# A change to a kernel

A Trainium2 kernel in raw Bass. Each change is traced through the code before it is run; then its result is given, and at the end why.

## The inputs

The reference program's inputs, by name, type and shape:

~~~text
L0_attn_x: float32 [8, 512, 128]
L0_attn_Wq: float32 [128, 1024]
L0_attn_bq: float32 [1024]
L0_attn_Wk: float32 [128, 64]
L0_attn_bk: float32 [64]
L0_attn_Wv: float32 [128, 64]
L0_attn_bv: float32 [64]
L0_attn_Wo: float32 [1024, 128]
L0_attn_bo: float32 [128]
L0_ffn_gate_w: float32 [128, 8]
L0_ffn_gate_b: float32 [8]
L0_ffn_w1: float32 [8, 128, 128]
L0_ffn_b1: float32 [8, 128]
L0_ffn_w2: float32 [8, 128, 128]
L0_ffn_b2: float32 [8, 128]
L0_ffn_w3: float32 [8, 128, 128]
L0_ffn_b3: float32 [8, 128]
~~~

## The kernel

This version passes the check below. Parts that the changes do not touch are left out, as marked.

~~~python
from contextlib import ExitStack
import concourse.bass as bass
from concourse import mybir
F32 = mybir.dt.float32
F32R = mybir.dt.float32r
ALU = mybir.AluOpType
ACT = mybir.ActivationFunctionType
AX = mybir.AxisListType
P = 128
EPS = 1e-5
def wait(engine, semaphore, value):
    if isinstance(value, int) and value <= 0:
        return
    engine.wait_ge(semaphore, value)
def at(start, count=1):
    return slice(start, start + count) if isinstance(start, int) else bass.ds(start, count)
def macaron_kernel(nc, x, Wq, bq, Wk, bk, Wv, bv, Wo, bo, gate_w, gate_b, w1, b1, w2, b2, w3, b3, out):
    B, S, D = x.shape
    E = gate_w.shape[1]
    DK = Wk.shape[1]
    H = Wq.shape[1] // DK
    TPB = S // P
    NT = B * TPB
    NCH = H * DK // P
    SLOT = 32
    GROUPS = B // TPB
    QUADS = H // TPB
    HPQ = H // QUADS
    STEPS = HPQ * TPB
    SCALE = float(DK) ** -0.5
    assert D == P and E == 8 and DK == 64 and TPB == 4 and HPQ == 4
    with ExitStack() as ctx:
        def sb(name, shape, dt=F32):
            return ctx.enter_context(nc.sbuf_tensor(name, shape, dt))
        def bank(name):
            return ctx.enter_context(nc.psum_tensor(name, [P, 512], F32))
        def sem(name):
            return ctx.enter_context(nc.semaphore(name))
        xs = sb("xs", [P, NT, D])
        ident = sb("ident", [P, P])
        ones = sb("ones", [P, P])
        whi = sb("whi", [P, 3, E, P], F32R)
        wlo = sb("wlo", [P, 3, E, P], F32R)
        wqhi = sb("wqhi", [P, H * DK], F32R)
        wqlo = sb("wqlo", [P, H * DK], F32R)
        gws = sb("gws", [P, SLOT])
        wks = sb("wks", [P, 2 * DK])
        wvs = sb("wvs", [P, DK])
        wos = sb("wos", [P, NCH, D])
        R_B1, R_B2, R_B3, R_BQ, R_BO, R_BK, ROWS = 0, E, 2 * E, 3 * E, 3 * E + NCH, 3 * E + NCH + 1, 3 * E + NCH + 2
        bcol = sb("bcol", [P, ROWS])
# ... lines 52 to 54 left out
        prio = sb("prio", [P, E])
        stats = sb("stats", [P, NT, 6])
        mean = sb("mean", [P, NT])
        mdif = sb("mdif", [P, NT])
        var = sb("var", [P, NT])
        sq = sb("sq", [P, NT])
# ... lines 61 to 67 stand in the diff
        gst = sb("gst", [P, GROUPS, 4])
        tm = sb("tm", [P, NT])
        indp = sb("indp", [P, NT, SLOT])
        picksT = sb("picksT", [P, 2, B, P])
        indT, wT = (picksT[:, u] for u in range(2))
        t1 = xn[:, :, :, :].rearrange("p u j d -> p u (j d)")
        t2 = sb("t2", [P, 2, S])
        wraw = [picksT[:, 0, :, :].rearrange("p b t -> p (b t)"), picksT[:, 1, :, :].rearrange("p b t -> p (b t)"),
                t2[:, :, :].rearrange("p u s -> p (u s)"), wos[:, :, :].rearrange("p c n -> p (c n)")]
        vacc = sb("vacc", [P, E, B])
# ... lines 78 to 84 stand in the diff
        wp = wb1[:, 3:5, :].rearrange("p u s -> p (u s)").rearrange("p (t e) -> p t e", e=SLOT)
        def small(k):
            return wb1[:, 5 + k // 2, 256 * (k % 2):256 * (k % 2 + 1)].rearrange("p (t e) -> p t e", e=E)
        pt, ta, tb, oh1, oh2, wtok = (small(k) for k in range(6))
        brow = wb1[0:ROWS, 4, 0:P]
        QA = sb("QA", [P, QUADS, HPQ, S], F32R)
# ... lines 91 to 97 left out
        mT = KBn_mT[DK:DK + STEPS, 0:P]
        Vh = sb("Vh", [P, TPB, 3, DK], F32R)
# ... lines 100 to 106 stand in the diff
        xaT = t1[:, 1, :]
# ... lines 108 to 110 left out
        zc = t2[0:HPQ * 16, 0, TPB * DK:TPB * DK + S // 16]
        rc = t2[0:HPQ * 16, 0, TPB * DK + S // 16:TPB * DK + 2 * S // 16]
# ... lines 113 to 128 stand in the diff
        s_id0 = sem("ident_zeroed")
        s_id = sem("ident_ready")
        s_bt = sem("bias_transposed")
        s_bc = sem("bias_columns")
        s_nb3 = sem("negated_b3")
        s_stats = sem("token_stats")
        s_ln = sem("ln_chain")
        s_var = sem("variance_ready")
        s_std = sem("std_ready")
        def ffn_sems(f):
            names = ("xn_done", "xn_transposed", "xnT_ready", "logits_done", "gate_chain", "logits_biased",
# ... lines 140 to 146 stand in the diff
        s_axn = sem("a_xn_done")
        s_x0f, s_x0d = sem("x0_filled"), sem("x0_drained")
        s_x1f, s_x1d = sem("x1_filled"), sem("x1_drained")
        s_khi = sem("k_high")
# ... lines 151 to 155 left out
        s_st, s_exp, s_pv = sem("scoresT_done"), sem("exp_done"), sem("pv_done")
        s_xal = sem("xa_low")
        s_lop, s_lod = sem("exp_low_by_pool"), sem("exp_low_by_dve")
        s_oz = sem("head_taken")
# ... lines 160 to 165 stand in the diff
        def x0_use(b, idx):
            return X0_START + X0_PER_B * b + idx
        def x1_use(b, idx):
            return X1_PER_B * b + idx
        def x0_of_q(b, i, ch):
# ... lines 171 to 182 stand in the diff
            first, last = (isinstance(b, int) and b == e for e in (0, B - 1))
# ... lines 184 to 190 left out
        X1_ALL = X1_PER_B * B
        LAG = 3
# ... lines 193 to 225 left out
        def before(b, i, n, steps):
# ... lines 227 to 232 stand in the diff
                body(b, True, True)
            body(B - 1, True, False)
        @block.sync
# ... lines 236 to 248 stand in the diff
            for j in range(TPB):
                sp.dma_start(gbc[SLOT * j:SLOT * j + E, :], gate_b.rearrange("(e c) -> e c", c=1)).then_inc(s_gb, 16)
            for k, a in enumerate((w1, w2, w3)):
                sp.dma_start(wraw[k].rearrange("p (e o) -> p e o", e=E), a.rearrange("e d o -> d e o")).then_inc(s_wf, 16)
# ... lines 253 to 257 left out
            def weights_out(f):
                s = F[f]
                sp.wait_ge(s["wT_ready"], 2)
# ... lines 261 to 269 stand in the diff
                load_wb(0, 0)
                sp.wait_ge(s["wb_loaded"], 16)
                sp.wait_ge(s["wsum_done"], 1)
# ... lines 273 to 281 left out
            def send_sums(b, i):
# ... lines 283 to 290 left out
                wait(sp, s_rc, g + 1)
                sp.dma_start(rzd[i % 2].rearrange("u h (q r) -> (u h q) r", q=16), rc).then_inc(s_rzd, 16)
                wait(sp, s_rzd, 16 * (g + 1))
# ... lines 294 to 299 stand in the diff
                        if i:
# ... lines 301 to 317 left out
        def _(pool):
# ... lines 319 to 327 left out
            def exp_low(b, i, n):
                N = STEPS * (QUADS * b + i) + n
                pool.wait_ge(s_exp, N + 1)
                pool.tensor_tensor(Pl[:, n % PD, :], PT[:, n % PD, :], Ph[:, n % PD, :].bitcast(F32), ALU.subtract
                                   ).then_inc(s_lop, 1)
# ... lines 333 to 349 stand in the diff
                    pool.wait_ge(s["h2_high"], m + 1)
                    pool.tensor_tensor(h2l[:, e % 2, :], t2[:, e % 2, :], h2h[:, e % 2, :].bitcast(F32), ALU.subtract
                                       ).then_inc(s["h2_ready"], 1)
                def body(b):
                    for e in range(E):
# ... lines 355 to 362 stand in the diff
                def body(b, has_prev, has_next):
                    for i in range(QUADS):
                        for n in range(STEPS):
                            if n % TPB != TPB - 1:
                                exp_low(b, i, n)
                            for stage, arg in side_steps(i, n, has_prev, has_next):
                                if stage == "q_copy":
                                    q_copy(b + arg[0], *arg[1:])
# ... lines 371 to 379 stand in the diff
        @block.tensor
# ... lines 381 to 417 stand in the diff
                        q = b % TPB
                        mm = pe.transpose(banks[b // TPB][:, P * q:P * (q + 1)],
# ... lines 420 to 424 left out
            def experts(f):
# ... lines 426 to 434 left out
                def layer2(e, m):
                    pe.wait_ge(s["h1_ready"], m + 1)
                    wait(pe, s["relu2_done"], m - 1)
                    product(psP[e % 2][:, :], 1, e, h1h[:, e % 2, :], h1l[:, e % 2, :]).then_inc(s["l2_done"], 1)
                def layer3(e, m):
                    pe.wait_ge(s["h2_ready"], m + 1)
# ... lines 441 to 447 stand in the diff
                layer1(0, 0, 0)
# ... lines 449 to 465 left out
            def update(f):
                s = F[f]
                pe.wait_ge(s["v_ready"], 1)
                pe.wait_ge(s["wsum_done"], 1)
# ... lines 470 to 477 stand in the diff
                wait(pe, s_x1d, x1_of_xt(b))
# ... lines 479 to 485 left out
            def v_proj(b):
                wait(pe, s_x0d, x0_of_v(b))
                for j in range(TPB):
                    mm = pe.matmul(X0[:, DK * j:DK * (j + 1)], xaT[:, P * j:P * (j + 1)], wvs[:, :], start=True, stop=True)
                mm.then_inc(s_x0f, 1)
            def q_proj(b, i, ch):
                c = 2 * i + ch
                wait(pe, s_x0d, x0_of_q(b, i, ch))
                if ch == 0:
                    pe.wait_ge(s_xal, b + 1)
                cols = slice(P * c, P * (c + 1))
                pe.matmul(X0[:, :], wqhi[:, cols], XA[:, 0, :], start=True, stop=False)
                pe.matmul(X0[:, :], wqhi[:, cols], XA[:, 1, :], start=False, stop=False)
# ... lines 499 to 506 stand in the diff
# ... lines 507 to 526 left out
            def weigh(b, i, n):
# ... lines 528 to 541 left out
                pe.matmul(ps, vh, Pl[:, n % PD, :], start=False, stop=(t == TPB - 1)).then_inc(s_pv, 1)
# ... lines 543 to 549 stand in the diff
                    mm.then_inc(s_x1f, 1)
            def y_back(b):
                wait(pe, s_x1d, x1_of_yt(b))
                for j in range(TPB):
# ... lines 554 to 571 stand in the diff
                            late = before(b, i, n, LAG) if n >= LAG or i or has_prev else None
# ... lines 573 to 592 left out
                            if late and n:
                                weigh(*late)
# ... lines 595 to 605 stand in the diff
# ... lines 606 to 608 left out
# ... lines 609 to 637 stand in the diff
                    act.copy(wT[:, TPB * g:TPB * (g + 1), :].rearrange("p b t -> p (b t)"), psP[g][:, :]).then_inc(s["wT_ready"], 1)
# ... lines 639 to 698 left out
            def take_head(b, i, h):
                act.wait_ge(s_pv, TPB * (H * b + HPQ * i + h + 1))
                wait(act, s_sc, QUADS * b + i - 1)
                act.copy(OZ[:, HPQ * (i % 2) + h, :], psO[h % 2][:, :]).then_inc(s_oz, 1)
# ... lines 703 to 713 stand in the diff
                        for n in range(STEPS):
# ... lines 715 to 724 left out
                            if n % TPB == LAG and (n > LAG or i or has_prev):
# ... lines 726 to 739 stand in the diff
        def _(dve):
# ... lines 741 to 754 left out
            def ln_link(ins):
                ln_count[0] += 1
                ins.then_inc(s_ln, 1)
                dve.wait_ge(s_ln, ln_count[0])
            def tile_stats(b):
                for j in range(TPB):
# ... lines 761 to 824 stand in the diff
                    dve.wait_ge(s["picks_transposed"], g + 1)
                    dve.tensor_copy(indT[:, TPB * g:TPB * (g + 1), :].rearrange("p b t -> p (b t)"), psS[g][:, :]
                                    ).then_inc(s["indT_ready"], 1)
                dve.wait_ge(s["picks_transposed"], 2 * GROUPS + 1)
                dve.tensor_reduce(wsum[:, :], psX[0][:, 0:NT * E].rearrange("p (t e) -> p e t", e=E), AX.X, ALU.add
# ... lines 830 to 835 stand in the diff
# ... lines 836 to 860 left out
            def update(f):
                s = F[f]
                count = [0]
                def link(ins):
                    count[0] += 1
                    ins.then_inc(s["v_chain"], 1)
                    dve.wait_ge(s["v_chain"], count[0])
# ... lines 868 to 873 left out
                dve.tensor_scalar(vrep[:, :, 0:E], vv[:, 0:1, :].to_broadcast([P, TPB, E]), 0.5, None, ALU.mult
                                  ).then_inc(s["v_ready"], 1)
                dve.wait_ge(s["v_transposed"], 1)
# ... lines 877 to 891 stand in the diff
                    t = at(TPB * b + j)
                    ins = dve.tensor_scalar(xn[:, 0, j, :], xs[:, t, :].rearrange("p o d -> p (o d)"), mean[:, t], rstd[:, t],
# ... lines 894 to 899 left out
            def v_bias(b):
                wait(dve, s_x0f, x0_of_v(b) + 1)
                wait(dve, s_vsw, b)
                dve.tensor_tensor(Vn, X0[:, 0:TPB * DK].rearrange("p (j d) -> p j d", j=TPB),
                                  bvb[:, :].unsqueeze(1).to_broadcast([P, TPB, DK]), ALU.add).then_inc(s_x0d, 1)
            def q_low(b, i, ch, r):
                c = 2 * i + ch
                wait(dve, s_qhi, 2 * (QUADS * b + i) + ch + 1)
                rows = slice(DK * r, DK * (r + 1))
                ins = dve.scalar_tensor_tensor(out=QA[DK:2 * DK, i, 2 * ch + r, :], in0=X0[rows, :],
                                               scalar=bcol[rows, R_BQ + c:R_BQ + c + 1], in1=QA[0:DK, i, 2 * ch + r, :],
                                               op0=ALU.add, op1=ALU.subtract)
                if r == 1:
                    ins.then_inc(s_x0d, 1)
# ... lines 914 to 920 left out
            def switch_keys(b):
                wait(dve, s_st, H * TPB * b)
                wait(dve, s_x0d, x0_of_k(b) + 1)
                dve.tensor_copy(KA[:, :], KAn[:, :])
                dve.tensor_copy(KB[0:DK, :], KBn).then_inc(s_ksw, 1)
# ... lines 926 to 935 left out
            def exp_low(b, i, n):
                g = QUADS * b + i
                dve.wait_ge(s_exp, STEPS * g + n + 1)
                dve.tensor_tensor(Pl[:, n % PD, :], PT[:, n % PD, :], Ph[:, n % PD, :].bitcast(F32), ALU.subtract
                                  ).then_inc(s_lod, 1)
            def reciprocals(b, i):
                g = QUADS * b + i
                wait(dve, s_zc, 16 * HPQ * (g + 1))
                wait(dve, s_rzd, 16 * g)
                dve.reciprocal(rc, zc).then_inc(s_rc, 1)
            def scale(b, i, par):
# ... lines 947 to 955 left out
                if par == 1:
                    ins.then_inc(s_sc, 1)
            def add_y(b):
                wait(dve, s_x1f, x1_of_yt(b) + 1)
# ... lines 960 to 980 stand in the diff
# ... lines 981 to 984 left out
                            for stage, arg in side_steps(i, n, has_prev, has_next):
# ... lines 986 to 1003 left out
                                elif stage == "max_row":
                                    max_turned(nb, ni)
                                    if i == 1 and has_prev:
                                        tile_stats(b - 1)
# ... lines 1008 to 1032 stand in the diff
_INS = ["L0_attn_x", "L0_attn_Wq", "L0_attn_bq", "L0_attn_Wk", "L0_attn_bk", "L0_attn_Wv", "L0_attn_bv", "L0_attn_Wo",
# ... lines 1034 to 1051 left out
~~~

## The check

Each version is built for the chip and then run in the instruction-level simulator with its race detector on. The run must end, and the outputs must be finite and agree with the reference within bounds. A version can fail by a data race, a semaphore race, a deadlock, NaN or inf, wrong values, a read of memory that it has not written, or a refusal by the build. The simulator fills memory that was never written with NaN and refuses most reads of bytes that still belong to an earlier tile.

## Change 1, to the kernel above

~~~diff
--- before.py
+++ after.py
@@ -61,7 +61,6 @@
         std = sb("std", [P, NT])
         rstd = sb("rstd", [P, NT])
         xn = sb("xn", [P, 2, TPB, D])
-        xnT = sb("xnT", [P, B, S])
         wb0 = sb("wb_even", [P, E, S], F32R)
         wb1 = sb("wb_odd", [P, E, S])
         wbs = (wb0[:, :, :].bitcast(F32), wb1[:, :, :])
@@ -78,7 +77,7 @@
         wsum = sb("wsum", [P, E])
         vv = sb("vv", [P, 2, E])
         vrep = sb("vrep", [P, TPB, SLOT])
-        VB = xn[:, 0, :, :]
+        VB = xn[:, 1, :, :]
         wd = nc.dram_tensor("wd", [E, B, TPB, P], F32, kind="Internal").ap()
         prs = wb1[:, 0:GROUPS, :]
         lgs = wb1[:, 2, :]
@@ -100,7 +99,7 @@
         Vl = sb("Vl", [P, TPB, 3, DK], F32R)
         mx = sb("mx", [P, 2, STEPS])
         rzd = nc.dram_tensor("rzd", [2, 2, 2, S], F32, kind="Internal").ap()
-        OT = xnT
+        OT = sb("OT_xnT", [P, NCH, S])
         PT = picksT[:, :, :, :].rearrange("p u b t -> p (u b t)").rearrange("p (n s) -> p n s", s=S)
         PD = 4
         Ph, Pl = wb0[:, 0:PD, :], wb0[:, PD:2 * PD, :]
@@ -113,16 +112,20 @@
         OZ = wb1
         xh = QB[:, 0:2, :, :].rearrange("p u h s -> p (u h) s")
         xl = QB[:, 2:4, :, :].rearrange("p u h s -> p (u h) s")
+        def xnT(f, b):
+            return PT[:, b % PD, :] if f else OT[:, b, :]
         h1h, h1l, h2h, h2l = (QA[:, k, 0:2, :] for k in range(4))
         psS = [bank("psS0"), bank("psS1")]
         psP = [bank("psP0"), bank("psP1")]
         psO = [bank("psO0"), bank("psO1")]
         X0, X1 = psX = [bank("psX0"), bank("psX1")]
+        update_banks = psS + psP + psO
         s_x = [sem(f"x_loaded{b}") for b in range(B)]
         s_wf = sem("split_weights_loaded")
         s_wh = sem("weights_high")
         s_wl = sem("weights_low")
         s_wa = sem("attn_weights_loaded")
+        s_wo = sem("Wo_loaded")
         s_rows = sem("bias_rows_loaded")
         s_gb = sem("gate_bias_loaded")
         s_zero = sem("zeroed")
@@ -140,7 +143,7 @@
                      "gate_exp", "probs_ready", "probs_transposed", "picked", "picks_transposed", "indT_ready",
                      "wT_ready", "wsum_done", "wd_written", "wb_loaded", "l1_done", "l2_done", "l3_done",
                      "relu1_done", "relu2_done", "l3_bank_free", "h1_high", "h1_ready", "h2_high", "h2_ready",
-                     "x_low", "pads_zeroed", "v_chain", "v_ready", "v_transposed",
+                     "x_low", "v_chain", "v_ready", "v_transposed",
                      "VB_ready", "update_done", "x_updated")
             return {n: sem(f"f{f}_{n}") for n in names}
         F = [ffn_sems(0), ffn_sems(1)]
@@ -160,6 +163,8 @@
         s_zc, s_rc, s_rzd, s_rzb = sem("sums_spread"), sem("reciprocals"), sem("reciprocals_written"), sem("reciprocals_back")
         s_sc = sem("quad_scaled")
         s_out = sem("out_written")
+        s_pads = sem("pads_zeroed")
+        s_u, s_uc = sem("update_added"), sem("update_copied")
         block = ctx.enter_context(nc.Block())
         X0_START, X0_PER_B = 6, 10
         X1_PER_B = 7
@@ -171,12 +176,12 @@
             if i >= 2:
                 return x0_use(b, 2 * (i - 2) + ch)
             if isinstance(b, int) and b == 0:
-                return 2 + 2 * i + ch
+                return 1 + 3 * i + ch
             return x0_use(b - 1, 6 + 2 * i + ch)
         def x0_of_k(b):
             return 0 if isinstance(b, int) and b == 0 else x0_use(b - 1, 4)
         def x0_of_v(b):
-            return 1 if isinstance(b, int) and b == 0 else x0_use(b - 1, 5)
+            return 3 if isinstance(b, int) and b == 0 else x0_use(b - 1, 5)
         def x1_of_xt(b):
             return 0 if isinstance(b, int) and b == 0 else x1_use(b - 1, 3)
         def x1_of_mt(b, i):
@@ -227,6 +232,21 @@
             if n >= steps:
                 return b, i, n - steps
             return (b, i - 1, n - steps + STEPS) if i else (b - 1, QUADS - 1, n - steps + STEPS)
+        def gate_steps(f):
+            part = [("stats", b) for b in range(TPB)]
+            if f == 0:
+                return (part + [("moments", 0), ("root", 0)] + [("turn", b) for b in range(TPB)] +
+                        [("stats", b) for b in range(TPB, B)] + [("moments", 1), ("root", 1)] +
+                        [("turn", TPB), ("turn", TPB + 1), ("weights", 0), ("bias", 0), ("turn", TPB + 2),
+                         ("turn", TPB + 3), ("exp", 0), ("weights", 1), ("bias", 1), ("exp", 1),
+                         ("weights", 2), ("probs", 0), ("probs", 1), ("choose", (0, GROUPS))])
+            return ([("moments", 4), ("end_exp_low", None), ("root", 4), ("end_weigh", None), ("end_head", None)] +
+                    [("turn", 0), ("out", (0, 1, 2)), ("turn", 1), ("turn", 2), ("reciprocals", None)] +
+                    [("turn", b) for b in range(3, B - 1)] +
+                    [("bias", 0), ("scale", 0), ("scale", 1), ("out", (3,)), ("exp", 0), ("y_bias", None), ("probs", 0), ("y_back", None), ("add_y", None),
+                     ("stats", B - 1), ("moments", 5), ("root", 5), ("turn", B - 1), ("choose", (0, 1)),
+                     ("bias", 1), ("exp", 1), ("probs", 1), ("choose", (1, 2))])
+        PARTS = [slice(0, NT // 2), slice(NT // 2, NT), slice(0, TPB), slice(TPB, NT), slice(0, NT - TPB), slice(NT - TPB, NT)]
         def bodies(engine, body):
             body(0, False, True)
             with engine.Fori(1, B - 1) as b:
@@ -236,13 +256,14 @@
         def _(sp):
             def load_x(b):
                 sp.dma_start(xs[:, TPB * b:TPB * (b + 1), :], x[b].rearrange("(j p) d -> p j d", p=P)).then_inc(s_x[b], 16)
-            load_x(0)
+            for b in range(TPB):
+                load_x(b)
             for r, a in ((R_B1, b1), (R_B2, b2), (R_B3, b3), (R_BQ, bq.rearrange("(c p) -> c p", p=P)),
                          (R_BO, bo.rearrange("(c p) -> c p", p=P))):
                 sp.dma_start(brow[r:r + a.shape[0], :], a).then_inc(s_rows, 16)
             for c in range(2):
                 sp.dma_start(brow[R_BK:R_BK + 1, DK * c:DK * (c + 1)], bk.rearrange("(c p) -> c p", p=DK)).then_inc(s_rows, 16)
-            for b in range(1, B):
+            for b in range(TPB, B):
                 load_x(b)
             sp.wait_ge(s_zero, 3)
             sp.dma_start(gws[:, 0:E], gate_w).then_inc(s_gb, 16)
@@ -261,9 +282,6 @@
                 for j in range(TPB):
                     sp.dma_start(wd[:, :, j, :], wT[SLOT * j:SLOT * j + E, :, :]).then_inc(s["wd_written"], 16)
                 sp.wait_ge(s["wd_written"], 16 * TPB)
-                if f == 0:
-                    sp.wait_ge(s_wl, 4)
-                    sp.dma_start(wos[:, :, :], Wo.rearrange("(c p) n -> p c n", p=P)).then_inc(s_wa, 16)
                 def load_wb(b, slot):
                     sp.dma_start(wbs[slot], wd[:, b, :, :].rearrange("e j p -> e (j p)").partition_broadcast(P)
                                  ).then_inc(s["wb_loaded"], 16)
@@ -294,6 +312,8 @@
                 for par in range(2):
                     sp.dma_start(rzb[DK * par:DK * (par + 1), :, :], rzd[i % 2, par].partition_broadcast(DK)).then_inc(s_rzb, 16)
             def attention():
+                sp.wait_ge(s_wl, 4)
+                sp.dma_start(wos[:, :, :], Wo.rearrange("(c p) n -> p c n", p=P)).then_inc(s_wo, 16)
                 place_max_row(0, 0)
                 def body(b, has_prev, has_next):
                     for i in range(QUADS):
@@ -333,17 +353,26 @@
             def xa_low(b):
                 wait(pool, s_x1d, x1_of_xt(b) + 1)
                 pool.tensor_tensor(XA[:, 1, :], xaT, XA[:, 0, :].bitcast(F32), ALU.subtract).then_inc(s_xal, 1)
-            def weights_low():
-                for k in range(4):
-                    pool.wait_ge(s_wh, k + 1)
-                    hi, lo = (wqhi[:, :], wqlo[:, :]) if k == 3 else (
-                        t[:, k, :, :].rearrange("p e o -> p (e o)") for t in (whi, wlo))
-                    pool.tensor_tensor(lo, wraw[k], hi.bitcast(F32), ALU.subtract).then_inc(s_wl, 1)
+            def weight_low(k):
+                pool.wait_ge(s_wh, k + 1)
+                hi, lo = (wqhi[:, :], wqlo[:, :]) if k == 3 else (
+                    t[:, k, :, :].rearrange("p e o -> p (e o)") for t in (whi, wlo))
+                pool.tensor_tensor(lo, wraw[k], hi.bitcast(F32), ALU.subtract).then_inc(s_wl, 1)
             def gate(f):
                 s = F[f]
-                for b in range(B):
-                    pool.wait_ge(s["xnT_ready"], b + 1)
-                    pool.tensor_tensor(xl[:, b, :], xnT[:, b, :], xh[:, b, :].bitcast(F32), ALU.subtract).then_inc(s["x_low"], 1)
+                for stage, arg in gate_steps(f):
+                    if stage == "turn":
+                        if f == 1 and arg == B - 1:
+                            pool.wait_ge(s_sc, QUADS * B)
+                            pads()
+                        pool.wait_ge(s["xnT_ready"], arg + 1)
+                        pool.tensor_tensor(xl[:, arg, :], xnT(f, arg), xh[:, arg, :].bitcast(F32), ALU.subtract
+                                           ).then_inc(s["x_low"], 1)
+                    elif stage == "weights":
+                        weight_low(arg)
+            def pads():
+                pool.memset(indp[:, :, :], 0.0)
+                pool.memset(wp, 0.0).then_inc(s_pads, 1)
             def experts(f):
                 s = F[f]
                 def split2(e, m):
@@ -355,8 +384,16 @@
                         split2(e, E * b + e)
                 with pool.Fori(0, B) as b:
                     body(b)
+            def add_update(b):
+                pool.wait_ge(s_uc, b)
+                xb = xs[:, TPB * b:TPB * (b + 1), :].rearrange("p j d -> p (j d)")
+                pool.tensor_tensor(xb, xb, wb1[:, b - 1, :], ALU.add).then_inc(s_u, 1)
             def attention():
+                for b in range(1, B - 2):
+                    add_update(b)
                 xa_low(0)
+                for b in range(B - 2, B):
+                    add_update(b)
                 for i in range(2):
                     for ch in range(2):
                         q_copy(0, i, ch)
@@ -371,9 +408,11 @@
                                 elif stage == "x_low":
                                     xa_low(b + 1)
                 bodies(pool, body)
+            pool.wait_ge(s_bt, 1)
+            pads()
             gate(0)
-            weights_low()
             experts(0)
+            weight_low(3)
             attention()
             gate(1)
             experts(1)
@@ -381,37 +420,52 @@
         def _(pe):
             pe.wait_ge(s_id, 1)
             pe.wait_ge(s_rows, 16 * 7)
-            pe.transpose(psX[0][:, 0:ROWS], brow[:, :], ident[0:ROWS, 0:ROWS]).then_inc(s_bt, 1)
+            pe.transpose(psP[0][:, 0:ROWS], brow[:, :], ident[0:ROWS, 0:ROWS]).then_inc(s_bt, 1)
             def gate(f):
                 s = F[f]
                 def turn_x(b):
                     pe.wait_ge(s["xn_done"], TPB * (b + 1))
                     wait(pe, s["xnT_ready"], b - 1)
                     for j in range(TPB):
-                        mm = pe.transpose(psX[b % 2][:, P * j:P * (j + 1)], xn[:, b % 2, j, :], ident[:, :])
+                        mm = pe.transpose(psS[b % 2][:, P * j:P * (j + 1)], xn[:, b % 2, j, :], ident[:, :])
                     mm.then_inc(s["xn_transposed"], 1)
                 def logits(b):
+                    if f == 0 and b == 0:
+                        pe.wait_ge(s_gb, 16 * (1 + TPB))
                     pe.wait_ge(s["xnT_ready"], b + 1)
                     q = b % TPB
-                    pe.matmul(psO[b // TPB][SLOT * q:SLOT * (q + 1), :], gws[:, :], xnT[:, b, :], start=True, stop=True
+                    pe.matmul(psO[b // TPB][SLOT * q:SLOT * (q + 1), :], gws[:, :], xnT(f, b), start=True, stop=True
                               ).then_inc(s["logits_done"], 1)
+                pending = None
+                for stage, arg in gate_steps(f):
+                    if stage == "turn":
+                        if f == 1 and arg == 0:
+                            pe.wait_ge(s_oz, H * B)
+                        turn_x(arg)
+                        if pending is not None:
+                            logits(pending)
+                        pending = arg
+                    elif pending is not None and stage in ("bias", "weights", "stats", "out", "reciprocals"):
+                        logits(pending)
+                        pending = None
+                    if stage == "probs":
+                        pe.wait_ge(s["probs_ready"], arg + 1)
+                        if f == 1 and arg == 1:
+                            pe.wait_ge(s_x1d, X1_ALL)
+                        for j in range(TPB):
+                            mm = pe.transpose(psX[arg][:, P * j:P * (j + 1)], prs[:, arg, P * j:P * (j + 1)], ident[:, :])
+                        mm.then_inc(s["probs_transposed"], 1)
+                    elif stage == "end_weigh":
+                        for n in range(STEPS - LAG, STEPS):
+                            weigh(B - 1, QUADS - 1, n)
+                    elif stage == "out":
+                        for k in arg:
+                            out_proj(B - 1, k)
+                    elif stage == "y_back":
+                        y_back(B - 1)
                 if f == 0:
                     pe.wait_ge(s_bc, 1)
-                    pe.wait_ge(s_gb, 16 * (1 + TPB))
-                else:
-                    pe.wait_ge(s_x1d, X1_ALL)
-                for b in range(B):
-                    turn_x(b)
-                    if b:
-                        logits(b - 1)
-                logits(B - 1)
-                for g in range(GROUPS):
-                    pe.wait_ge(s["probs_ready"], g + 1)
-                    if g == 0:
-                        pe.wait_ge(s["xnT_ready"], B)
-                    for j in range(TPB):
-                        mm = pe.transpose(psX[g][:, P * j:P * (j + 1)], prs[:, g, P * j:P * (j + 1)], ident[:, :])
-                    mm.then_inc(s["probs_transposed"], 1)
+                pe.wait_ge(s["xnT_ready"], B)
                 pe.wait_ge(s["picked"], 1)
                 for src, banks in ((indp, psS), (wp, psP)):
                     for b in range(B):
@@ -441,7 +495,7 @@
                     pe.wait_ge(s["l3_bank_free"], m + 1)
                     product(psO[e % 2][:, :], 2, e, h2h[:, e % 2, :], h2l[:, e % 2, :]).then_inc(s["l3_done"], 1)
                 if f == 0:
-                    pe.wait_ge(s_wl, 4)
+                    pe.wait_ge(s_wl, 3)
                 pe.wait_ge(s["x_low"], B)
                 pe.wait_ge(s["indT_ready"], GROUPS)
                 pe.wait_ge(s["wT_ready"], GROUPS)
@@ -470,8 +524,13 @@
                 pe.transpose(psX[0][:, 0:P], vrep[:, :, :].rearrange("p j e -> p (j e)"), ident[:, :]).then_inc(s["v_transposed"], 1)
                 pe.wait_ge(s["VB_ready"], 1)
                 for b in range(B):
-                    wait(pe, s["x_updated"], b - 1)
-                    pe.matmul(psS[b % 2][:, :], indT[:, b, :], VB[:, :, :].rearrange("p j d -> p (j d)"), start=True, stop=True
+                    bank = update_banks[b % len(update_banks)]
+                    if f == 0 and b >= len(update_banks):
+                        pe.wait_ge(s["x_updated"], 1)
+                        wait(pe, s_uc, b - len(update_banks))
+                    elif f == 1:
+                        wait(pe, s["x_updated"], b + 1 - len(update_banks))
+                    pe.matmul(bank[:, :], indT[:, b, :], VB.rearrange("p j d -> p (j d)"), start=True, stop=True
                               ).then_inc(s["update_done"], 1)
             def x_turn(b):
                 pe.wait_ge(s_axn, b + 1)
@@ -499,8 +558,9 @@
                 pe.matmul(X0[:, :], wqlo[:, cols], XA[:, 0, :], start=False, stop=True).then_inc(s_x0f, 1)
             def scores_for_max(b, i, k):
                 g = QUADS * b + i
+                if k in (0, STEPS // 2):
+                    wait(pe, s_x0d, x0_of_q(b, i, 2 * k // STEPS) + 1)
                 if k == 0:
-                    wait(pe, s_x0d, x0_of_q(b, i, 1) + 1)
                     if i == 0:
                         pe.wait_ge(s_khi, b + 1)
                 wait(pe, s_max, STEPS * g + k - 1)
@@ -543,7 +603,8 @@
             def out_proj(b, k):
                 if k == 0:
                     wait(pe, s_x1d, x1_of_op(b))
-                    pe.wait_ge(s_sc, QUADS * (b + 1))
+                    pe.wait_ge(s_wo, 16)
+                pe.wait_ge(s_sc, QUADS * b + k + 1)
                 for c in (2 * k, 2 * k + 1):
                     mm = pe.matmul(X1[:, :], wos[:, c, :], OT[:, c, :], start=(c == 0), stop=(c == NCH - 1))
                 if c == NCH - 1:
@@ -554,18 +615,22 @@
                     mm = pe.transpose(X1[:, P * j:P * (j + 1)], yT[:, P * j:P * (j + 1)], ident[:, :])
                 mm.then_inc(s_x1f, 1)
             def attention():
-                pe.wait_ge(F[0]["x_updated"], B)
-                pe.wait_ge(s_wa, 16 * 5)
+                pe.wait_ge(s_wa, 16 * 4)
+                pe.wait_ge(s_wl, 4)
                 x_turn(0)
                 k_proj(0)
-                v_proj(0)
                 q_proj(0, 0, 0)
-                q_proj(0, 0, 1)
+                pe.wait_ge(s_uc, B - 1)
                 for k in range(STEPS):
                     scores_for_max(0, 0, k)
-                    if k % 6 == 2 and k < 12:
-                        q_proj(0, 1, k // 6)
+                    if k == 2:
+                        q_proj(0, 0, 1)
+                    elif k == 9:
+                        v_proj(0)
+                    elif k == 11:
+                        q_proj(0, 1, 0)
                 turn_max(0, 0)
+                q_proj(0, 1, 1)
                 def body(b, has_prev, has_next):
                     for i in range(QUADS):
                         for n in range(STEPS):
@@ -595,11 +660,6 @@
                             if ("max_row", None) in stages:
                                 turn_max(nb, ni)
                 bodies(pe, body)
-                for n in range(STEPS - LAG, STEPS):
-                    weigh(B - 1, QUADS - 1, n)
-                for k in range(QUADS):
-                    out_proj(B - 1, k)
-                y_back(B - 1)
             gate(0)
             experts(0)
             update(0)
@@ -609,29 +669,39 @@
             update(1)
         @block.scalar
         def _(act):
-            act.wait_ge(s_bt, 1)
-            act.copy(bcol[:, :], psX[0][:, 0:ROWS]).then_inc(s_bc, 1)
-            def weights_high():
-                act.wait_ge(s_wf, 64)
-                for k in range(4):
-                    dst = wqhi[:, :] if k == 3 else whi[:, k, :, :].rearrange("p e o -> p (e o)")
-                    act.copy(dst, wraw[k]).then_inc(s_wh, 1)
+            def weight_high(k):
+                if k == 0:
+                    act.wait_ge(s_wf, 64)
+                dst = wqhi[:, :] if k == 3 else whi[:, k, :, :].rearrange("p e o -> p (e o)")
+                act.copy(dst, wraw[k]).then_inc(s_wh, 1)
             def root(k):
                 act.wait_ge(s_var, k + 1)
-                act.activation(std[:, :], var[:, :], ACT.Sqrt).then_inc(s_std, 1)
+                act.activation(std[:, PARTS[k]], var[:, PARTS[k]], ACT.Sqrt).then_inc(s_std, 1)
             def gate(f):
                 s = F[f]
-                for b in range(B):
-                    act.wait_ge(s["xn_transposed"], b + 1)
-                    act.copy(xh[:, b, :], psX[b % 2][:, :])
-                    act.copy(xnT[:, b, :], psX[b % 2][:, :]).then_inc(s["xnT_ready"], 1)
+                for stage, arg in gate_steps(f):
+                    if stage == "turn":
+                        act.wait_ge(s["xn_transposed"], arg + 1)
+                        if f == 1:
+                            wait(act, s["x_low"], arg - PD + 1)
+                            wait(act, s["logits_done"], arg - PD + 1)
+                        act.copy(xh[:, arg, :], psS[arg % 2][:, :])
+                        act.copy(xnT(f, arg), psS[arg % 2][:, :]).then_inc(s["xnT_ready"], 1)
+                    elif stage == "weights":
+                        weight_high(arg)
+                    elif stage == "root":
+                        root(arg)
+                    elif stage == "exp":
+                        act.wait_ge(s["logits_biased"], arg + 1)
+                        act.activation(prs[:, arg, :], lgs, ACT.Exp, bias=gst[:, arg, 0:1], accum_out=gst[:, arg, 1:2]
+                                       ).then_inc(s["gate_exp"], 1)
+                    elif stage == "end_head":
+                        take_head(B - 1, QUADS - 1, HPQ - 1)
+                    elif stage == "y_bias":
+                        y_bias(B - 1)
                 if f == 0:
-                    weights_high()
-                for g in range(GROUPS):
-                    act.wait_ge(s["logits_biased"], g + 1)
-                    act.activation(prs[:, g, :], lgs, ACT.Exp, bias=gst[:, g, 0:1], accum_out=gst[:, g, 1:2]
-                                   ).then_inc(s["gate_exp"], 1)
-                if f == 0:
+                    act.wait_ge(s_bt, 1)
+                    act.copy(bcol[:, :], psP[0][:, 0:ROWS]).then_inc(s_bc, 1)
                     act.wait_ge(s_wl, 2)
                 for g in range(GROUPS):
                     act.wait_ge(s["picks_transposed"], GROUPS + g + 1)
@@ -703,11 +773,21 @@
             def y_bias(b):
                 wait(act, s_x1f, x1_of_op(b) + 1)
                 act.activation(yT, X1[:, :], ACT.Identity, bias=bcol[:, R_BO:R_BO + 1]).then_inc(s_x1d, 1)
+            def copy_update(b):
+                act.wait_ge(F[0]["update_done"], b + 1)
+                act.copy(wb1[:, b - 1, :], update_banks[b % len(update_banks)][:, :]).then_inc(s_uc, 1)
             def attention():
+                for b in range(1, TPB):
+                    copy_update(b)
+                root(2)
+                for b in range(TPB, B):
+                    copy_update(b)
                 x_turned(0)
                 k_high(0)
                 for i in range(2):
                     for ch in range(2):
+                        if i == 1 and ch == 1:
+                            root(3)
                         q_high(0, i, ch)
                 def body(b, has_prev, has_next):
                     for i in range(QUADS):
@@ -726,14 +806,10 @@
                                 hb, hi, hn = before(b, i, n, LAG + 1)
                                 take_head(hb, hi, hn // TPB)
                 bodies(act, body)
-                take_head(B - 1, QUADS - 1, HPQ - 1)
-                y_bias(B - 1)
-            root(0)
             gate(0)
             experts(0)
-            root(1)
+            weight_high(3)
             attention()
-            root(2)
             gate(1)
             experts(1)
         @block.vector
@@ -761,64 +837,103 @@
                     ins = dve.bn_stats(stats[:, at(TPB * b + j), :].rearrange("p o k -> p (o k)"),
                                        xs[:, at(TPB * b + j), :].rearrange("p o d -> p (o d)"))
                 return ins
-            def finish_stats(k):
-                dve.wait_ge(s_stats, k + 1)
-                ln_link(dve.tensor_tensor(mean[:, :], stats[:, :, 1], stats[:, :, 4], ALU.add))
-                ln_link(dve.tensor_tensor(mdif[:, :], stats[:, :, 1], stats[:, :, 4], ALU.subtract))
-                ln_link(dve.tensor_tensor(var[:, :], stats[:, :, 2], stats[:, :, 5], ALU.add))
-                ln_link(dve.tensor_tensor(sq[:, :], mdif[:, :], mdif[:, :], ALU.mult))
-                ln_link(dve.tensor_scalar(var[:, :], var[:, :], 1.0 / D, EPS, ALU.mult, ALU.add))
-                ln_link(dve.tensor_scalar(mean[:, :], mean[:, :], 0.5, None, ALU.mult))
-                dve.scalar_tensor_tensor(out=var[:, :], in0=sq[:, :], scalar=0.25, in1=var[:, :], op0=ALU.mult, op1=ALU.add
+            def moments(k):
+                t = PARTS[k]
+                ln_link(dve.tensor_tensor(mean[:, t], stats[:, t, 1], stats[:, t, 4], ALU.add))
+                ln_link(dve.tensor_tensor(mdif[:, t], stats[:, t, 1], stats[:, t, 4], ALU.subtract))
+                ln_link(dve.tensor_tensor(var[:, t], stats[:, t, 2], stats[:, t, 5], ALU.add))
+                ln_link(dve.tensor_tensor(sq[:, t], mdif[:, t], mdif[:, t], ALU.mult))
+                ln_link(dve.tensor_scalar(var[:, t], var[:, t], 1.0 / D, EPS, ALU.mult, ALU.add))
+                ln_link(dve.tensor_scalar(mean[:, t], mean[:, t], 0.5, None, ALU.mult))
+                dve.scalar_tensor_tensor(out=var[:, t], in0=sq[:, t], scalar=0.25, in1=var[:, t], op0=ALU.mult, op1=ALU.add
                                          ).then_inc(s_var, 1)
+            def invert(k):
                 dve.wait_ge(s_std, k + 1)
-                ln_link(dve.reciprocal(rstd[:, :], std[:, :]))
+                ln_link(dve.reciprocal(rstd[:, PARTS[k]], std[:, PARTS[k]]))
             def gate(f):
                 s = F[f]
-                for b in range(B):
+                count = [0]
+                def link(ins):
+                    count[0] += 1
+                    ins.then_inc(s["gate_chain"], 1)
+                    dve.wait_ge(s["gate_chain"], count[0])
+                def normal(b):
                     wait(dve, s["xn_transposed"], b - 1)
                     for j in range(TPB):
                         t = TPB * b + j
                         dve.tensor_scalar(xn[:, b % 2, j, :], xs[:, t, :], mean[:, t:t + 1], rstd[:, t:t + 1],
                                           ALU.subtract, ALU.mult).then_inc(s["xn_done"], 1)
-                count = [0]
-                def link(ins):
-                    count[0] += 1
-                    ins.then_inc(s["gate_chain"], 1)
-                    dve.wait_ge(s["gate_chain"], count[0])
-                dve.memset(indp[:, :, :], 0.0)
-                link(dve.memset(wp, 0.0))
-                if f == 0:
-                    dve.wait_ge(s_gb, 16 * (1 + TPB))
-                for g in range(GROUPS):
+                def bias(g):
                     dve.wait_ge(s["logits_done"], TPB * (g + 1))
                     wait(dve, s["gate_exp"], g)
+                    if f == 0 and g == 0:
+                        dve.wait_ge(s_gb, 16 * (1 + TPB))
                     link(dve.tensor_scalar(lgs, psO[g][:, :], gbc[:, 0:1], None, ALU.add))
                     dve.tensor_reduce(gst[:, g, 0:1], lgs, AX.X, ALU.max, negate=True).then_inc(s["logits_biased"], 1)
+                def probs(g):
                     dve.wait_ge(s["gate_exp"], g + 1)
                     link(dve.reciprocal(gst[:, g, 2:3], gst[:, g, 1:2]))
                     dve.tensor_scalar(prs[:, g, :], prs[:, g, :], gst[:, g, 2:3], None, ALU.mult).then_inc(s["probs_ready"], 1)
-                for g in range(GROUPS):
-                    dve.wait_ge(s["probs_transposed"], g + 1)
-                    src = psX[g][:, :].rearrange("p (j b e) -> p b j e", j=TPB, b=TPB)[:, :, :, 0:E]
-                    dst = pt[:, TPB * TPB * g:TPB * TPB * (g + 1), :].rearrange("p (b j) e -> p b j e", b=TPB)
-                    for q in range(TPB):
-                        ins = dve.tensor_copy(dst[:, q], src[:, q])
+                def choose(g0, g1):
+                    n = TPB * TPB
+                    for g in range(g0, g1):
+                        dve.wait_ge(s["probs_transposed"], g + 1)
+                        src = psX[g][:, :].rearrange("p (j b e) -> p b j e", j=TPB, b=TPB)[:, :, :, 0:E]
+                        dst = pt[:, n * g:n * (g + 1), :].rearrange("p (b j) e -> p b j e", b=TPB)
+                        for q in range(TPB):
+                            ins = dve.tensor_copy(dst[:, q], src[:, q])
                     link(ins)
-                tmb = tm[:, :].unsqueeze(2).to_broadcast([P, NT, E])
-                prb = prio[:, :].unsqueeze(1).to_broadcast([P, NT, E])
-                for oh, left in ((oh1, pt), (oh2, tb)):
-                    link(dve.tensor_reduce(tm[:, :], left, AX.X, ALU.max))
-                    link(dve.tensor_tensor(ta, left, tmb, ALU.is_equal))
-                    link(dve.tensor_tensor(ta, ta, prb, ALU.mult))
-                    link(dve.tensor_reduce(tm[:, :], ta, AX.X, ALU.max))
-                    link(dve.tensor_tensor(oh, ta, tmb, ALU.is_equal))
-                    if oh is oh1:
-                        link(dve.scalar_tensor_tensor(out=tb, in0=oh, scalar=-2.0, in1=pt,
-                                                      op0=ALU.mult, op1=ALU.add))
-                link(dve.tensor_tensor(indp[:, :, 0:E], oh1, oh2, ALU.add))
-                link(dve.tensor_tensor(wtok[:, :, :], indp[:, :, 0:E], pt, ALU.mult))
-                dve.tensor_copy(wp[:, :, 0:E], wtok[:, :, :]).then_inc(s["picked"], 1)
+                    t = slice(n * g0, n * g1)
+                    tmb = tm[:, t].unsqueeze(2).to_broadcast([P, n * (g1 - g0), E])
+                    prb = prio[:, :].unsqueeze(1).to_broadcast([P, n * (g1 - g0), E])
+                    for oh, left in ((oh1, pt), (oh2, tb)):
+                        link(dve.tensor_reduce(tm[:, t], left[:, t, :], AX.X, ALU.max))
+                        link(dve.tensor_tensor(ta[:, t, :], left[:, t, :], tmb, ALU.is_equal))
+                        link(dve.tensor_tensor(ta[:, t, :], ta[:, t, :], prb, ALU.mult))
+                        link(dve.tensor_reduce(tm[:, t], ta[:, t, :], AX.X, ALU.max))
+                        link(dve.tensor_tensor(oh[:, t, :], ta[:, t, :], tmb, ALU.is_equal))
+                        if oh is oh1:
+                            link(dve.scalar_tensor_tensor(out=tb[:, t, :], in0=oh[:, t, :], scalar=-2.0, in1=pt[:, t, :],
+                                                          op0=ALU.mult, op1=ALU.add))
+                    if g0 == 0:
+                        dve.wait_ge(s_pads, f + 1)
+                    link(dve.tensor_tensor(indp[:, t, 0:E], oh1[:, t, :], oh2[:, t, :], ALU.add))
+                    link(dve.tensor_tensor(wtok[:, t, :], indp[:, t, 0:E], pt[:, t, :], ALU.mult))
+                    ins = dve.tensor_copy(wp[:, t, 0:E], wtok[:, t, :])
+                    if g1 == GROUPS:
+                        ins.then_inc(s["picked"], 1)
+                for stage, arg in gate_steps(f):
+                    if stage == "stats":
+                        if f == 0:
+                            dve.wait_ge(s_x[arg], 16)
+                        else:
+                            dve.wait_ge(s_x1d, X1_ALL)
+                        ins = tile_stats(arg)
+                    elif stage == "moments":
+                        if f == 0 or arg == 5:
+                            ins.then_inc(s_stats, 1)
+                            dve.wait_ge(s_stats, {0: 1, 1: 2, 5: 5}[arg])
+                        elif arg == 4:
+                            dve.wait_ge(s_lod, H * B - 1)
+                        moments(arg)
+                    elif stage == "root":
+                        invert(arg)
+                    elif stage == "turn":
+                        normal(arg)
+                    elif stage == "bias":
+                        bias(arg)
+                    elif stage == "probs":
+                        probs(arg)
+                    elif stage == "choose":
+                        choose(*arg)
+                    elif stage == "end_exp_low":
+                        exp_low(B - 1, QUADS - 1, STEPS - 1)
+                    elif stage == "reciprocals":
+                        reciprocals(B - 1, QUADS - 1)
+                    elif stage == "scale":
+                        scale(B - 1, QUADS - 1, arg)
+                    elif stage == "add_y":
+                        add_y(B - 1)
                 if f == 0:
                     dve.wait_ge(s_wl, 1)
                 for g in range(GROUPS):
@@ -830,6 +945,8 @@
                                   ).then_inc(s["wsum_done"], 1)
             def experts(f):
                 s = F[f]
+                if f == 0:
+                    dve.wait_ge(s_bc, 1)
                 dve.tensor_scalar(nb3[:, :], bcol[:, R_B3:R_B3 + E], -1.0, None, ALU.mult).then_inc(s["l3_bank_free"], 2)
                 dve.wait_ge(s["l3_bank_free"], 2)
                 def split1(e, m):
@@ -877,15 +994,10 @@
                 for j in range(TPB):
                     ins = dve.tensor_copy(VB[SLOT * j:SLOT * (j + 1), j, :], psX[0][SLOT * j:SLOT * (j + 1), 0:P])
                 ins.then_inc(s["VB_ready"], 1)
-                for b in range(B):
+                for b in range(1 if f == 0 else B):
                     dve.wait_ge(s["update_done"], b + 1)
                     xb = xs[:, TPB * b:TPB * (b + 1), :].rearrange("p j d -> p (j d)")
-                    dve.tensor_tensor(xb, xb, psS[b % 2][:, :], ALU.add).then_inc(s["x_updated"], 1)
-                    if f == 0:
-                        dve.wait_ge(s["x_updated"], b + 1)
-                        ins = tile_stats(b)
-                if f == 0:
-                    ins.then_inc(s_stats, 1)
+                    dve.tensor_tensor(xb, xb, update_banks[b % len(update_banks)][:, :], ALU.add).then_inc(s["x_updated"], 1)
             def x_normal(b):
                 wait(dve, s_x1f, 0 if isinstance(b, int) and b == 0 else x1_of_xt(b - 1) + 1)
                 for j in range(TPB):
@@ -960,21 +1072,45 @@
                 xb = xs[:, at(TPB * b, TPB), :]
                 dve.tensor_tensor(xb, xb, X1[:, :].rearrange("p (j d) -> p j d", j=TPB), ALU.add).then_inc(s_x1d, 1)
             def attention():
+                dve.wait_ge(F[0]["x_updated"], 1)
+                tile_stats(0).then_inc(s_stats, 1)
+                dve.wait_ge(s_stats, 3)
+                moments(2)
+                invert(2)
                 x_normal(0)
+                def updated_stats(b):
+                    dve.wait_ge(s_u, b)
+                    return tile_stats(b)
+                for b in range(1, TPB):
+                    updated_stats(b)
                 k_low(0)
-                v_bias(0)
-                for ch in range(2):
-                    for r in range(2):
-                        q_low(0, 0, ch, r)
+                updated_stats(TPB)
+                updated_stats(TPB + 1)
+                for r in range(2):
+                    q_low(0, 0, 0, r)
                 for k in range(STEPS):
                     row_max(0, 0, k)
-                    if k % 6 == 4 and k < 12:
+                    if k == 2:
+                        updated_stats(TPB + 2)
+                    elif k == 3:
                         for r in range(2):
-                            q_low(0, 1, k // 6, r)
-                    if k == 0:
-                        switch_keys(0)
-                        switch_values(0)
+                            q_low(0, 0, 1, r)
+                    elif k == 5:
+                        updated_stats(TPB + 3).then_inc(s_stats, 1)
+                    elif k == 6:
+                        dve.wait_ge(s_stats, 4)
+                        moments(3)
+                    elif k == 10:
+                        v_bias(0)
+                    elif k == 13:
+                        for r in range(2):
+                            q_low(0, 1, 0, r)
                 max_turned(0, 0)
+                switch_keys(0)
+                invert(3)
+                for r in range(2):
+                    q_low(0, 1, 1, r)
+                switch_values(0)
                 def body(b, has_prev, has_next):
                     for i in range(QUADS):
                         for n in range(STEPS):
@@ -1008,25 +1144,10 @@
                     if has_next:
                         switch_keys(b + 1)
                 bodies(dve, body)
-                exp_low(B - 1, QUADS - 1, STEPS - 1)
-                reciprocals(B - 1, QUADS - 1)
-                scale(B - 1, QUADS - 1, 0)
-                scale(B - 1, QUADS - 1, 1)
-                add_y(B - 1)
-                dve.wait_ge(s_x1d, X1_ALL)
-                tile_stats(B - 1).then_inc(s_stats, 1)
-            for b in range(B):
-                dve.wait_ge(s_x[b], 16)
-                ins = tile_stats(b)
-            ins.then_inc(s_stats, 1)
-            finish_stats(0)
-            dve.wait_ge(s_bc, 1)
             gate(0)
             experts(0)
             update(0)
-            finish_stats(1)
             attention()
-            finish_stats(2)
             gate(1)
             experts(1)
             update(1)
~~~

### Trace

1. Hunks in order.
- SBUF: the `xnT` tensor goes and `OT` becomes its own tensor of [P, NCH, S]. `VB` moves to `xn[:, 1]`. `xnT(f, b)` returns `OT[:, b]` for f=0 and `PT[:, b % 4]` for f=1.
- New semaphores: `s_wo`, `s_pads`, `s_u`, `s_uc`. `update_banks` names six PSUM banks. X0 use numbers for the first q and v change.
- `gate_steps` orders the gate stages on Pool, PE, ACT and DVE, and `PARTS` gives the token slices; the end of attention is folded into gate(1).
- SP: the load order changes, and `Wo` moves into attention.
- Pool: `weight_low(k)`, `pads`, `add_update`.
- PE: turns move to psS, the bias transpose to psP[0], and the update runs over six banks.
- ACT: partial roots, `copy_update`, late `bcol`.
- DVE: partial moments, two-part `choose`, statistics during attention.

2. Sizes. X0 numbering holds q for i=2,3 at 0..3, k at 4, v at 5 and next q at 6..9, so QUADS=4, H=16, STEPS=16. With GROUPS=2, B=8 and NT=32. NCH=8, so the new `OT` has the bytes of the old `xnT`; no growth.

3. X0 order for batch 0. PE issues k, q00, q01 (k==2), v (k==9), q10 (k==11), q11. The numbers are 0, 1+0=1, 2, 3, 1+3=4, 5. DVE drains in the order k_low, q00, q01 (after row_max 3), v_bias (10), q10 (13), q11. Scores 0..7 need x0d 2 and scores 8..15 need x0d 3, which `k in (0, STEPS // 2)` waits for. Does q11 deadlock on ACT? `root(3)` sits before it and needs s_var 4 from `moments(3)` at row_max 6, which needs s_u 7, already fed by Pool before its q_copy. It advances.

4. Update 0. Matmuls b=0..5 go to six banks. b=6 waits `x_updated` 1 (bank psS0 was added by DVE), and b=7 waits s_uc 1 (psS1 copied by ACT). Copies b=1..7 write `wb1[:, 0..6]` and raise s_uc to b; Pool adds after `wait_ge(s_uc, b)`, from SBUF only, so its operands are legal. DVE reads after s_u ≥ b. PE waits s_uc 7 before scores take the banks.

5. Does `x_normal(0)` overwrite VB? It writes `xn[:, 0, j, :]` while VB is now `xn[:, 1]`. ACT's `x_turned(0)` writes into `xaT`, that same half, only after `copy_update(7)` waited update_done 8. VB's readers are finished by then.

6. Do OZ writes (wb1) hit Pool's last add? `take_head` needs s_pv, which needs Pool's exp_low, later on Pool than add_update(7). Ordered.

7. Roots and moments. s_var runs 1..6 over parts 0..5 and each root waits k+1; s_std matches in `invert`. s_stats reaches 1, 2 in gate 0, 3, 4 in attention, 5 in gate 1, matching `{0: 1, 1: 2, 5: 5}`.

8. Gate 0 memory. `pads()` writes wp in wb1 slots 3 and 4; `brow` is in slot 4, but Pool first waits s_bt. `bcol` is copied late from psP[0], and the picks transposes into psP wait s_bc 1. `weight_low(2)` reads t2 raw; PE waits s_wl 3 before layer 1, so relu2 cannot overwrite it. `Wo` overwrites `wos` after s_wl 4, and out_proj waits s_wo 16.

9. Gate 1 progress. PE weighs steps 13..15, ACT takes the last head, and PE turn 0 waits s_oz 128. out 0..2 need s_sc 29..31; out 3 needs 32, after both scales. DVE's `bias(0)` needs logits_done 4, issued by then. y_bias, y_back, add_y and stats 7 follow in one order on all engines. No cycle appears. `lgs` and `prs` are slots 0..2, while quad 3's OZ lies in slots 4..7; pads wait s_sc 32.

10. The new home of xnT in gate 1. PT views all of picksT: [2, 8, 128] per partition flattens to 2048 elements in four slots of 512. Slots 0, 1 are indT; slots 2, 3 are wT. Slot 3 is exactly `wT[:, 4:8, :]`. Slot reuse between turns is covered: ACT waits x_low and logits_done at arg-3. For turn 7 that is 4, which releases turn 3's reads of slot 3.

11. Who orders the final Pool reads before indT and wT are written? Turns 4, 5, 6, 7 fill slots 0, 1, 2, 3. Pool reads each by `pool.tensor_tensor(xl[:, arg, :], xnT(f, arg), ...)`, x_low 5..8. For turns 4..6, DVE's `choose(0, 1)` waits `s_pads` 2. Pool raises that after its turn-6 subtraction, so those reads precede the picks.

12. Turn 7 differs. Pool runs `pads()`, raising s_pads to 2, then waits xnT_ready 8, then reads slot 3 and raises x_low to 8. The s_pads value therefore says nothing about this read.

13. The writer is ACT's `act.copy(wT[:, TPB * g:TPB * (g + 1), :]...)` with g=1, bytes of slot 3. Its waits are `picks_transposed` ≥ 4 and, for f=0 only, s_wl 2. Back along that chain: PE waits `xnT_ready` B (ACT's own increment) and `picked`; DVE raises picked after choose(1, 2), whose visible waits are probs_transposed and its own chain. bias(1) waits logits_done 8 from PE; exp and probs go between ACT, DVE and PE. None waits x_low 8. PE's `wait_ge(s["x_low"], B)` stands in experts, after the picks transposes.

14. Could a left-out line close it? PE's picks loop has five unseen lines after the transpose; the printed lines carry no such wait. The Trainium skill's architecture overview says engines run in parallel and synchronize only through semaphores, and that unsynced access to the same memory is a real hazard. PE's own read of slot 3 by logits(7) is ordered, since PE issues it before the picks and its increments reach ACT. Only Pool's read stays open. In the old code it read a separate `xnT`, so this overlap is new.

15. Gate 0 has no such overlap: its xnT is OT, and picksT holds wraw 0 and 1, guarded by `dve.wait_ge(s_wl, 1)` and `act.wait_ge(s_wl, 2)`. OT is next written in attention, after experts waited x_low 8.

16. Weighing. Counters, banks and stage order agree, and neither a deadlock nor uninitialised memory was found. In time Pool's read would usually end well before ACT's copy, so values would likely be right, but the printed waits place no order between them. The forecast is that the detector reports Pool's read of `PT[:, 3, :]` against ACT's write of `wT[:, 4:8]` in gate 1, a data race. The doubt is the unseen lines in PE's picks loop.

Verdict before the run: it fails with a data race (chance of passing: 32 in 100).

### Result

The version failed with a data race.

~~~text
RaceCondition: Single-core race (core 0)
WRITE(picksT) without proper synchronization with prior op READ(picksT) which is Pool instruction #558, but this WRITE is only synchronized with Pool instructions through #557.
Prior Instruction I-979 :  PL TensorTensor wait:S[f1_xnT_ready]>=8 out=[dt.float32r@QB_set+7680:[[8192, 128], [1, 512]]] in=[dt.float32@picksT_set+1536:[[2048, 128], [1, 512]], dt.float32@QB_set+3584:[[8192, 128], [1, 512]]] op=AluOpType.subtract  update:S[f1_x_low]++1
Current Instruction I-6183 : ACT TensorCopy wait:S[f1_picks_transposed]>=4 out=[dt.float32@picksT_set+1536:[[2048, 128], [1, 512]]] in=[dt.float32@psP1_set:[[512, 128], [1, 512]]]  update:S[f1_wT_ready]++1
~~~

## Trying a fix

Steps 12 and 13 found it. Pool instruction #558 is turn 7's subtraction, `picksT_set+1536` is `PT[:, 3, :]`, and ACT's I-6183 is the `wT` copy for `g` = 1. ACT has to wait for `f1_x_low` 8 before that copy.

~~~diff
--- before.py
+++ after.py
@@ -704,4 +704,6 @@
                     act.copy(bcol[:, :], psP[0][:, 0:ROWS]).then_inc(s_bc, 1)
                     act.wait_ge(s_wl, 2)
+                else:
+                    act.wait_ge(s["x_low"], B)
                 for g in range(GROUPS):
                     act.wait_ge(s["picks_transposed"], GROUPS + g + 1)
~~~

The new wait puts Pool's eighth subtraction before both `wT` copies in gate 1. Pool needs only `xnT_ready` 8 for it, which ACT has already raised, so no cycle arises. The `indT` copies and the first `wT` slot stay ordered through `s_pads` 2. The remaining risk is a fault in the second experts or the second update, which the first run may not have reached. Chance of passing: 85 in 100.

The patched version passed the check.

The run confirms that `f1_x_low` 8 closes the race and that no second fault shows in the simulator; the patched version was not run on a chip. It cures the fault. The `g` = 0 copy waits too, though it was already ordered; the same wait on PE before the picks transposes would also order the copy (not run). "Pool needs only `xnT_ready` 8" is false: before `pads()` and the turn-7 subtraction Pool's `gate(1)` also waits `s_sc` 32. No cycle follows, since DVE raises that count in the second of its two `scale` stages, before its own turn 7.

## Why change 1 failed

A write must be ordered after another engine's earlier read of the same bytes, by a signal raised after that read; the Trainium skill's architecture overview says engines run in parallel and meet only through semaphores. Before the change `xnT` had memory of its own, shared with `OT` but not with `picksT`. On a chip ACT could write the transposed gate weights under a late Pool read and spoil batch 7's low half (not run).

The trace in hindsight. The forecast was right. Steps 12 and 13 decided it, and both hold. Steps 5 and 6 leaned on the unseen bodies of `x_turned` and `weigh`. Step 14 left the unseen lines of PE's picks loop open, and the result settles that nothing there orders Pool's read. The patched version's pass bears out that the missing order was this one. Step 16's remark that the read would usually end well before is a guess about timing, not run.

To carry over. When a buffer is moved into memory that a later stage writes, follow the last trip's read on each engine to that write, and check that the signal relied on is raised after that read rather than just before it.
